# A change to a kernel

A Trainium2 kernel in raw Bass. Each change is traced through the code before it is run; then its result is given, and at the end why.

## The inputs

From the reference program:

~~~python
kernel_name = 'mk_conv_attn_hybrid_d4_conv_nchw512_r4_bdd4ac'
~~~

The reference program's inputs, by name, type and shape:

~~~text
x: float32 [2, 128, 16, 16]
L0_conv_wq: float32 [16, 128]
L0_conv_bq: float32 [16]
L0_conv_wk: float32 [16, 128]
L0_conv_bk: float32 [16]
L0_conv_wv: float32 [128, 128]
L0_conv_bv: float32 [128]
L0_conv_gamma_pos: float32 [1]
L0_conv_gamma_chan: float32 [1]
L0_conv_alpha: float32 [1]
L0_conv_beta: float32 [1]
L1_conv_weight: float32 [128, 128, 3, 3]
L1_conv_bias: float32 [128]
L1_conv_mask_weight: float32 [128]
L1_conv_filter: float32 [128, 1]
L2_attn_W_Q: float32 [128, 128]
L2_attn_b_Q: float32 [128]
L2_attn_W_K: float32 [128, 128]
L2_attn_b_K: float32 [128]
L2_attn_W_V: float32 [128, 128]
L2_attn_b_V: float32 [128]
L2_attn_W_O: float32 [128, 128]
L2_attn_b_O: float32 [128]
L2_ffn_Wr: float32 [8, 128]
L2_ffn_br: float32 [8]
L2_ffn_W1: float32 [8, 128, 256]
L2_ffn_b1: float32 [8, 256]
L2_ffn_W2: float32 [8, 256, 128]
L2_ffn_b2: float32 [8, 128]
L3_attn_l_in_w: float32 [384, 128]
L3_attn_l_in_b: float32 [384]
L3_attn_l_out_w: float32 [128, 128]
L3_attn_l_out_b: float32 [128]
L3_attn_g_in_w: float32 [384, 128]
L3_attn_g_in_b: float32 [384]
L3_attn_g_out_w: float32 [128, 128]
L3_attn_g_out_b: float32 [128]
L3_attn_ffn_w1: float32 [512, 128]
L3_attn_ffn_b1: float32 [512]
L3_attn_ffn_w2: float32 [128, 512]
L3_attn_ffn_b2: float32 [128]
L3_attn_ln1_g: float32 [128]
L3_attn_ln1_b: float32 [128]
L3_attn_ln2_g: float32 [128]
L3_attn_ln2_b: float32 [128]
L3_ffn_gate_w: float32 [128, 16]
L3_ffn_routing_bias: float32 [16]
L3_ffn_w1: float32 [16, 128, 1365]
L3_ffn_w2: float32 [16, 128, 1365]
L3_ffn_w3: float32 [16, 1365, 128]
L3_ffn_sw1: float32 [128, 1365]
L3_ffn_sw2: float32 [128, 1365]
L3_ffn_sw3: float32 [1365, 128]
~~~

## The kernel

This version passes the check below. Parts that the changes do not touch are left out, as marked.

~~~python
from contextlib import ExitStack
import concourse.bass as bass
from concourse import mybir
F32 = mybir.dt.float32
BF16 = mybir.dt.bfloat16
F32R = mybir.dt.float32r
ALU = mybir.AluOpType
ACT = mybir.ActivationFunctionType
AX = mybir.AxisListType
C = 128
B = 2
SIDE = 16
# ... lines 13 to 25 left out
SLOTS = 128
HALF = SLOTS // 2
# ... lines 28 to 30 left out
MIN_PAIRS = 7
MAX_PAIRS = 20
NI = MAX_PAIRS + 2
STEPS3 = 2 * NI
ROW_ID, ROW_WEIGHT, ROW_EXPERT, ROW_W = C, C + 1, C + 1 + K3, C + 1 + 2 * K3
# ... lines 36 to 84 left out
    before = [ROWS4 * v + q + 1 for v in range(u) for q in range(ROWS4) if UNIT_BANKS[v][q] == UNIT_BANKS[u][r]]
# ... lines 86 to 88 left out
def build(nc, x_in, conv_w, taps_w, att_w, experts2_w, b2_w, l3_w, rows_w, sw1_in, sw2_in, sw3_in, w1_in, w2_in, w3_in, sorted_rows, out):
    with ExitStack() as ctx:
        sems = {}
        def sem(name):
            if name not in sems:
                sems[name] = ctx.enter_context(nc.semaphore(name))
            return sems[name]
        def sb(name, shape, dt=F32):
            return ctx.enter_context(nc.sbuf_tensor(name, shape, dt))
# ... lines 98 to 117 left out
        bank = [ctx.enter_context(nc.psum_tensor(f"bank{i}", [128, 512], F32)) for i in range(8)]
# ... lines 119 to 137 left out
        ident = sb("ident", [128, 128])
# ... lines 139 to 155 left out
        blank = sb("blank", [128, ROW_W])
# ... lines 157 to 197 left out
        token_rows = sb("token_rows", [128, NT, ROW_W])
# ... lines 199 to 206 left out
        nothing = sb("nothing", [1, 1])
# ... lines 208 to 245 left out
        p_edge = sb("p_edge", [128, B, EDGE_K])
        p_edgeT = sb("p_edgeT", [128, B, EDGE])
        nmax3 = late("early", [128, NT, HALVES, 128])
        p3 = room("keys", [128, 2, ROWS4, 512])
        o3 = late("early", [128, 2, 512])
        rd3 = sb("rd3", [128, 16])
        ob3 = late("early", [128, B, 2, 2, PIX])
        hf3 = room("keys", [128, FT, N])
        lg3 = sb("lg3", [128, NT, E3])
        m3 = sb("m3", [128, NT])
        NS = len(STREAMS)
        e3 = sb("e3", [128, NT, K3])
        s3 = sb("s3", [128, NT])
        lgm3 = sb("lgm3", [128, NT, K3])
        best = sb("best", [128, NT, 8])
        best_at = sb("best_at", [128, NT, 8], mybir.dt.uint32)
        best_no = token_rows[:, :, ROW_EXPERT:ROW_EXPERT + K3]
        same = room("mixture", [128, NT, K3, E3])
        chosen = sb("chosen", [128, NT, E3])
        chosen_bf = sb("chosen_bf", [128, NT, E3], BF16)
        place = sb("place", [128, NT, K3])
        place_of = sb("place_of", [128, NT, E3])
        pick = sb("pick", [128, 2, NT, SLOTS])
        place_blocks = sb("place_blocks", [128, NT, K3])
        run_base = sb("run_base", [128, NS, RUN])
        in_run = room("mixture", [128, NT * K3, NS * RUN])
        chosen_no = sb("chosen_no", [128, NT * K3])
        row_base = sb("row_base", [128, NT * K3])
        row_no = sb("row_no", [128, NT * K3], mybir.dt.int32)
        halves = sb("halves", [128, E3])
        keys3 = sb("keys3", [128, E3])
        keys_left = sb("keys_left", [128, E3])
        ranked = sb("ranked", [128, E3])
        placed = room("mixture", [128, E3, E3])
        run_key = sb("run_key", [128, NS * RUN])
        run_halves = sb("run_halves", [128, NS, RUN])
        run_expert = sb("run_expert", [128, NS, RUN])
        run_next = sb("run_next", [128, NS, RUN - 1])
        run_end = sb("run_end", [128, NS, RUN])
        reach = room("mixture", [128, NS, NI, RUN - 1])
        moved = room("mixture", [128, NS, NI, RUN - 1])
        past = room("mixture", [128, NS, NI])
        longest = sb("longest", [128, 2])
        plan = sb("plan", [128, 2, 2, NI, 2])
        plan_int = sb("plan_int", [1, 2, 2, NI, 2], mybir.dt.int32)
        pairs = sb("pairs", [128, 2])
        pairs_int = sb("pairs_int", [1, 2], mybir.dt.int32)
        w1 = [[sb(f"w1_0{x}", [128, H_PAD]) for x in range(2)], [late("late", [128, H_PAD]) for x in range(2)]]
        w2 = [[sb(f"w2_0{x}", [128, H_PAD]) for x in range(2)], [late("late", [128, H_PAD]) for x in range(2)]]
        w3 = [[sb(f"w3_0{x}", [128, HT, C]) for x in range(2)], [late("late", [128, HT, C]) for x in range(2)]]
        silu = room("mixture", [128, 2, 512])
        hs = room("mixture", [128, 3, N])
        he = room("mixture", [128, 2, HT, SLOTS])
# ... lines 299 to 304 stand in the diff
        slot_weight = sb("slot_weight", [128, 2])
        slot_weights = sb("slot_weights", [128, K3])
        slot_expert = sb("slot_expert", [128, NI * 2])
        block = ctx.enter_context(nc.Block())
        @block.sync
        def _(sp):
            sp.dma_start(x0[:], x_in.rearrange("b c n -> c b n")).then_inc(sem("x_in"), 16)
            sp.dma_start(rows[:], rows_w.partition_broadcast(128)).then_inc(sem("rows_in"), 16)
            sp.dma_start(taps[:], taps_w).then_inc(sem("taps_in"), 16)
            sp.dma_start(att[:], att_w).then_inc(sem("att_in"), 16)
            sp.dma_start(b2[:], b2_w).then_inc(sem("b2_in"), 16)
            sp.dma_start(l3[:], l3_w).then_inc(sem("l3_in"), 16)
            for p in range(STEPS2):
                sp.dma_start(ew2[p][:], experts2_w[p, :, :]).then_inc(sem(f"ew2_in{p}"), 16)
            sp.wait_ge(sem("masks_made"), 1)
            sp.dma_start(sorted_rows.rearrange("k p w -> p k w"), blank[:].unsqueeze(1).broadcast_to([128, STEPS3, ROW_W]))\
                .then_inc(sem("rows_blank"), 16)
            for e in range(STEPS2, E2):
                p = e % STEPS2
                sp.wait_ge(sem("expert2_mm"), CREDIT + e - STEPS2 + 1)
                sp.dma_start(ew2[p][:], experts2_w[e, :, :]).then_inc(sem(f"ew2_in{p}"), 16)
            def load_up(p, x, a1, a2):
                sp.dma_start(w1[p][x][:, 0:H3], a1).then_inc(sem(f"up_in{p}{x}"), 16)
                sp.dma_start(w2[p][x][:, 0:H3], a2).then_inc(sem(f"up_in{p}{x}"), 16)
            def load_down(p, x, a3):
                sp.dma_start(w3[p][x][:, :, :].rearrange("p t d -> p (t d)"), a3).then_inc(sem(f"down_in{p}{x}"), 16)
            load_up(0, 0, sw1_in, sw2_in)
            load_down(0, 0, sw3_in)
            def up_weights(e):
                return (w1_in[bass.ds(e, 1), :, :].rearrange("e c h -> c (e h)"),
                        w2_in[bass.ds(e, 1), :, :].rearrange("e c h -> c (e h)"))
            def down_weights(e):
                return w3_in[bass.ds(e, 1), :, :].rearrange("e p h -> p (e h)")
            def expert(k, x):
                return sp.value_load(plan_int[0:1, 0, x, :, :].rearrange("a i l -> a (i l)")[:, bass.ds(k, 1)],
                                     min_val=0, max_val=E3 - 1)
            def is_other(k, x):
                return sp.value_load(plan_int[0:1, 1, x, :, :].rearrange("a i l -> a (i l)")[:, bass.ds(k, 1)],
                                     min_val=0, max_val=1)
            sp.wait_ge(sem("plan_ready"), 1)
            first = [expert(0, x) for x in range(2)]
            for x in range(2):
                load_up(1, x, *up_weights(first[x]))
            for x in range(2):
                load_down(1, x, down_weights(first[x]))
            second = [expert(1, x) for x in range(2)]
            load_up(0, 1, *up_weights(second[1]))
            load_down(0, 1, down_weights(second[1]))
            sp.wait_ge(sem("sb_mm"), HT)
# ... lines 354 to 364 stand in the diff
                sp.wait_ge(sem("b3_mm"), 3 * k)
                load_rows(p, k)
                for x in range(2):
                    with sp.If(other[x] > 0):
                        load_up(p, x, *up_weights(e[x]))
                    with sp.If(other[x] < 1):
                        sp.sem_inc(sem(f"up_in{p}{x}"), 32)
                sp.wait_ge(sem("down_mm"), k + 1)
                sp.sem_inc(sem("down_seen"), 1)
                for x in range(2):
                    with sp.If(other[x] > 0):
                        load_down(p, x, down_weights(e[x]))
                    with sp.If(other[x] < 1):
                        sp.sem_inc(sem(f"down_in{p}{x}"), 16)
            sp.wait_ge(sem("pairs_ready"), 1)
            n_pairs = sp.value_load(pairs_int[0:1, 0:1], min_val=MIN_PAIRS, max_val=MAX_PAIRS)
            with sp.Fori(1, n_pairs) as i:
                load_step(1, 2 * i)
                load_step(0, 2 * i + 1)
            single = sp.value_load(pairs_int[0:1, 1:2], min_val=0, max_val=1)
            with sp.If(single > 0):
                load_step(1, 2 * n_pairs)
            with sp.If(single < 1):
                load_rows(1, 2 * n_pairs)
            sp.wait_ge(sem("out_ready"), 1)
            sp.dma_start(out.rearrange("b c n -> c b n"), outT[:]).then_inc(sem("out_stored"), 16)
            sp.wait_ge(sem("out_stored"), 16)
        @block.gpsimd
        def _(pool):
            def select(out, pattern, base, mult, op, fill):
                return nc.gpsimd.affine_select(out=out, in_=out, compare_op=op, fill=fill, base=base, pattern=pattern,
                                               channel_multiplier=mult)
            made = [0]
            def make(ins):
                made[0] += 1
                ins.then_inc(sem("pool_step"), 1)
                pool.wait_ge(sem("pool_step"), made[0])
            nc.gpsimd.memset(ones_bf[:], 1.0).then_inc(sem("ones_bf_made"), 1)
            make(nc.gpsimd.memset(ident[:], 0.0))
            make(select(ident[:], [[-1, 128]], 0, 1, ALU.not_equal, 1.0))
            make(nc.gpsimd.memset(eps[:], EPS))
            nc.gpsimd.memset(ones[:], 1.0).then_inc(sem("ident_made"), 1)
            nc.gpsimd.memset(pad[:], 0.0).then_inc(sem("pad_made"), 1)
            g = group_mean[:].rearrange("p (g c) -> p g c", c=GROUP)
            make(nc.gpsimd.memset(group_mean[:], 1.0 / GROUP))
            make(select(g, [[-GROUP, C // GROUP], [0, GROUP]], 0, 1, ALU.is_ge, 0.0))
            make(select(g, [[GROUP, C // GROUP], [0, GROUP]], GROUP - 1, -1, ALU.is_ge, 0.0))
            nc.gpsimd.iota(ramp[:], pattern=[[1, SIDE]], base=1, channel_multiplier=0,
                           allow_small_or_imprecise_dtypes=True).then_inc(sem("group_made"), 1)
            g = head_block[:].rearrange("p (g c) -> p g c", c=HD)
            make(nc.gpsimd.memset(head_block[:], 1.0))
            make(select(g, [[-HD, HEADS], [0, HD]], 0, 1, ALU.is_ge, 0.0))
            make(select(g, [[HD, HEADS], [0, HD]], HD - 1, -1, ALU.is_ge, 0.0))
# ... lines 418 to 434 left out
            make(nc.gpsimd.tensor_copy(ident_bf[:], ident[:]))
# ... lines 436 to 444 left out
            make(nc.gpsimd.iota(stream_at[:], pattern=[[HALF, 2], [SLOTS, 2], [0, RUN]], base=0, channel_multiplier=0,
# ... lines 446 to 451 left out
            pool.sem_inc(sem("masks_made"), 1)
# ... lines 453 to 461 left out
            pool.sem_inc(sem("values_made"), 1)
# ... lines 463 to 466 left out
            pool.sem_inc(sem("values_made"), 1)
            pool.wait_ge(sem("rows_blank"), 16)
            pool.wait_ge(sem("row_no_ready"), 1)
            every_row = sorted_rows.rearrange("k p w -> (k p) w")
            for t in range(NT):
                for c in range(K3):
                    at = t * K3 + c
                    nc.gpsimd.indirect_dma_start(every_row, bass.IndirectOffsetOnAxis(ap=row_no[:, at:at + 1], axis=0),
                                                 token_rows[:, t, :], None).then_inc(sem("rows_sorted"), 16)
        @block.tensor
        def _(pe):
            mm = nc.tensor.matmul
            tr = nc.tensor.transpose
# ... lines 480 to 483 left out
            pe.sem_inc(sem("expert2_mm"), CREDIT)
            pe.sem_inc(sem("down_mm"), 1)
            pe.sem_inc(sem("scatter_mm"), 1)
            pe.sem_inc(sem("b3_mm"), len(GROUPS))
# ... lines 488 to 495 left out
            for t in range(NT):
                last = tr(bank[3][:, 128 * t:128 * t + 128], xf[:, 128 * t:128 * t + 128], ident[:])
# ... lines 498 to 515 left out
            for b in range(B):
                keep_warm(7, WARM_ATTEND0[b])
                pe.wait_ge(sem("p0_ready"), 4 * b + 4)
                for j in range(2):
                    for t in range(2):
                        last = tr(bank[b][:, j * PIX + 128 * t:j * PIX + 128 * t + 128],
                                  p0[:, b, t, 128 * j:128 * j + 128], ident[:])
                last.then_inc(sem("p0T_mm"), 1)
            pe.wait_ge(sem("pc_ready"), B)
            for b in range(B):
                last = tr(bank[2][:, C * b:C * b + C], pc[:, b, :], ident[:])
# ... lines 527 to 545 left out
            def turn_x2(b):
                pe.wait_ge(sem("x2_ready"), b + 1)
                for t in range(2):
                    last = tr(bank[7 if b else 3][:, 128 * t:128 * t + 128], x2[:, b, 128 * t:128 * t + 128], ident[:])
# ... lines 550 to 560 left out
            def ln_transpose(k, b, spare):
                keep_warm(spare, WARM_NORM[k])
                for t in range(NT):
                    pe.wait_ge(sem("y_ready"), NT * turn_of(k) + t + 1)
                    tr(bank[b + t // 2][:, 128 * (t % 2):128 * (t % 2) + 128], y[k][:, t, :], ident[:]).then_inc(sem("yT_mm"), 1)
# ... lines 566 to 584 left out
            for t in range(NT):
                pe.wait_ge(sem("kqb_ready"), t // 2 + 1)
                last = mm(bank[1][:, 128 * t:128 * t + 128], kqb[:, t // 2, :], ident[:], start=False,
# ... lines 588 to 590 left out
            for b in range(B):
                pe.wait_ge(sem("ek_ready"), b + 1)
                for t in range(2):
                    last = tr(bank[3][:, (2 * b + t) * 128:(2 * b + t) * 128 + 128], ek[:, b, 128 * t:128 * t + 128],
                              ident[:])
# ... lines 596 to 605 left out
            for t in range(NT):
                last = tr(bank[3][:, 128 * t:128 * t + 128], eq[:, t, :], ident[:])
# ... lines 608 to 619 left out
            for t in range(NT):
                last = mm(bank[7][:, 128 * t:128 * t + 128],
                          rden2[:, t, :, :].rearrange("p h c -> p (h c)"), ident[:],
# ... lines 623 to 665 left out
            for t in range(NT):
                last = tr(bank[0][0:E2, 128 * t:128 * t + 128], comb2[:, t, :], ident[:])
# ... lines 668 to 706 left out
            def score(to, s, half, r, one, other, n, first):
                rows4 = slice(32 * r, 32 * r + 32)
                return mm(to, one[s][half][rows4, first[0]:first[0] + 128], other[s][half][rows4, first[1]:first[1] + n],
# ... lines 710 to 736 left out
            def turn_maxima(s, half):
# ... lines 738 to 741 left out
                for t in range(NT):
                    last = tr(bank[5 if s else half][:, 128 * t:128 * t + 128], nmax3[:, t, half, :], ident[:])
# ... lines 744 to 779 left out
            def turn_edges():
                pe.wait_ge(sem("edge3_ready"), B)
                for b in range(B):
                    last = tr(bank[7][0:EDGE_K, 128 + EDGE * b:128 + EDGE * b + EDGE], p_edge[0:EDGE, b, :],
                              ident[0:EDGE, 0:EDGE])
# ... lines 785 to 800 left out
            def attend_local(u, a):
# ... lines 802 to 810 left out
                for w, (start, first, end) in enumerate(WINDOWS):
                    for i in range(ROWS4):
# ... lines 813 to 815 left out
                        else:
                            part = 128 * (w + a) - start
                            keys, p = slice(0, 128), p3[:, u % 2, i, part + first:part + end]
                        last = mm(to[r:r + 32, a * PIX + first:a * PIX + end], vl[keys, b * len(WINDOWS) + w, h, :], p,
# ... lines 820 to 878 left out
                images_product(bank[1 + f], c3("ffn1")[:, 128 * f:128 * f + 128], LN_MID3).then_inc(sem("ff3_mm"), 1)
            for b in range(B):
                for f in range(FT):
                    pe.wait_ge(sem("hf3_ready"), f + 1)
                    for t in range(2):
                        token = b * PIX + 128 * t
                        last = mm(bank[0 if b else 6][:, 128 * t:128 * t + 128], hf3[:, f, token:token + 128],
                                  c3("ffn2")[:, C * f:C * f + C], start=(f == 0 and t == 0),
                                  stop=(f == FT - 1 and t == 1), skip_group_check=True)
                last.then_inc(sem("ffn3_mm"), 1)
            keep_warm(1, WARM_NORM[LN_END3])
            pe.wait_ge(sem("lmv_ready"), LN_FFN3 + 1)
            for q in range(NT):
                mm(bank[7][:, 128 * q:128 * q + 128], t5[:, q, :], ident[:], start=(q == 0), stop=False,
                   skip_group_check=True)
            ln_transpose(LN_FFN3, 5, spare=1)
            yt = yT[LN_FFN3]
            for t in range(NT):
                wait_turned(LN_FFN3, t // 2)
                last = mm(bank[4][:, E3 * t:E3 * t + E3], yt[:, 128 * t:128 * t + 128], c3("gate"), start=True, stop=True)
            last.then_inc(sem("route_mm"), 1)
            def shared_up(t):
                if t >= 2:
                    pe.wait_ge(sem("hs_ready"), t - 1)
                if t == 0:
                    pe.wait_ge(sem("up_in00"), 32)
                mm(bank[t % 2][:, :], w1[0][0][:, 128 * t:128 * t + 128], yt[:], start=True, stop=True)\
                    .then_inc(sem("sa_mm"), 1)
                mm(bank[2 + t % 2][:, :], w2[0][0][:, 128 * t:128 * t + 128], yt[:], start=True, stop=True)\
                    .then_inc(sem("sb_mm"), 1)
            def shared_down(t):
                m = 128 if t < HT - 1 else H_LAST
                if t == 0:
                    pe.wait_ge(sem("down_in00"), 16)
                pe.wait_ge(sem("hs_ready"), t + 1)
                return mm(bank[7][:, :], w3[0][0][0:m, t, :], hs[0:m, t % 3, :], start=False, stop=False,
                          skip_group_check=True)
            def places():
                pe.wait_ge(sem("chosen_ready"), 1)
                flat = chosen_bf[:].rearrange("p t e -> p (t e)")
                mm(bank[6][:, 0:NT * E3], earlier_bf[:], flat, start=True, stop=False, skip_group_check=True)
                for t in range(NT - 1):
                    mm(bank[6][:, E3 * (t + 1):E3 * NT].rearrange("p (t e) -> p t e", e=E3), ones_bf[:],
                       chosen_bf[:, t, :].unsqueeze(1).broadcast_to([128, NT - 1 - t, E3]),
                       start=False, stop=False, skip_group_check=True)
                for t in range(NT):
                    last = mm(bank[6][:, E3 * NT:E3 * NT + E3], ones_bf[:], chosen_bf[:, t, :],
                              start=False, stop=(t == NT - 1), skip_group_check=True)
                last.then_inc(sem("places_mm"), 1)
            def gather_first(k):
                pe.wait_ge(sem("pick_ready"), 2 * k + 2)
                for t in range(NT):
# ... lines 931 to 939 stand in the diff
            for t in range(HT):
                shared_up(t)
                if t == 1:
                    places()
                if t == HT - 1:
                    for k in range(2):
                        gather_first(k)
                if t >= 1:
                    shared_down(t - 1).then_inc(sem("shared_down"), 1)
# ... lines 949 to 956 stand in the diff
                    count = uses + (p == 0 and x == 0)
                    pe.wait_ge(sem(f"up_in{p}{x}"), 32 * count)
                pe.wait_ge(sem("xe_ready"), k + 1)
                for g, (t0, t1) in enumerate(GROUPS):
                    slot = (3 * (1 - p) + g) % 2
                    pe.wait_ge(sem("he_ready"), 3 * k + g + 1)
                    for w, b, name in ((w1, slot, "a3_mm"), (w2, 2 + slot, "b3_mm")):
                        for t in range(t0, t1):
                            for x in range(2):
                                to = SLOTS * (t - t0) + HALF * x
                                for r in (0, HALF):
                                    last = mm(bank[b][r:r + HALF, to:to + HALF],
                                              w[p][x][:, 128 * t + r:128 * t + r + HALF],
# ... lines 970 to 977 stand in the diff
                for x in range(2):
                    pe.wait_ge(sem(f"down_in{p}{x}"), 16 * (uses + (p == 0 and x == 0)))
                for t in range(HT):
                    for g, (t0, _) in enumerate(GROUPS):
                        if t == t0:
                            pe.wait_ge(sem("he_ready"), CREDIT + 3 * k + g + 1)
                    m = 128 if t < HT - 1 else H_LAST
                    for x in range(2):
                        r = HALF * x
                        last = mm(bank[5][r:r + HALF, 0:C], he[0:m, p, t, r:r + HALF], w3[p][x][0:m, t, :],
                                  start=(t == 0), stop=(t == HT - 1), tile_position=(0, r))
                last.then_inc(sem("down_mm"), 1)
            n_pairs = pe.value_load(pairs_int[0:1, 0:1], min_val=MIN_PAIRS, max_val=MAX_PAIRS)
            with pe.Fori(0, n_pairs) as i:
                compute(1, 2 * i, i + 1)
                compute(0, 2 * i + 1, i + 1)
            single = pe.value_load(pairs_int[0:1, 1:2], min_val=0, max_val=1)
            with pe.If(single > 0):
                compute(1, 2 * n_pairs, n_pairs + 1, last_step=True)
                pe.wait_ge(sem("ye_ready"), 2 * n_pairs + 2)
                scatter(1).then_inc(sem("out_mm"), 1)
            with pe.If(single < 1):
                pe.wait_ge(sem("ye_ready"), 2 * n_pairs + 1)
                scatter(0).then_inc(sem("out_mm"), 1)
        @block.scalar
        def _(act):
            nc.scalar.dma_start(conv[:], conv_w).then_inc(sem("conv_in"), 16)
            act.wait_ge(sem("ident_made"), 1)
            nc.scalar.activation(nothing[:], ones[0:1, 0:1], ACT.Exp).then_inc(sem("table_loaded"), 1)
            act.wait_ge(sem("table_loaded"), 1)
            act.sem_inc(sem("h2_ready"), 2 * CREDIT)
            def copy(dst, src):
                return nc.scalar.activation(dst, src, ACT.Copy)
            act.wait_ge(sem("conv_in"), 16)
            act.wait_ge(sem("project0_mm"), 1)
            nc.scalar.activation(q0[:], bank[0][0:C8, :], ACT.Identity, bias=cc("bq")[0:C8, :]).then_inc(sem("qk0_ready"), 1)
            act.wait_ge(sem("project0_mm"), 3)
            copy(x0T[:].rearrange("p t c -> p (t c)"), bank[3][:, :]).then_inc(sem("x0T_ready"), 1)
            for b in range(B):
                act.wait_ge(sem("nmax0_ready"), b + 1)
                for t in range(2):
                    nc.scalar.activation(p0[:, b, t, :], bank[4 + b][:, PIX * t:PIX * t + PIX], ACT.Exp,
                                         bias=nmax0[:, b, t:t + 1], accum_out=sum0[:, b, t:t + 1])\
                        .then_inc(sem("exp0"), 1)
            act.wait_ge(sem("minc_ready"), 1)
            for b in range(B):
                nc.scalar.activation(pc[:, b, :], bank[6][:, C * b:C * b + C], ACT.Exp, bias=minc[:, b:b + 1], scale=-1.0,
                                     accum_out=sumc[:, b:b + 1]).then_inc(sem("expc"), 1)
            for b in range(B):
                act.wait_ge(sem("p0T_mm"), b + 1)
                copy(p0T[:, b, :, :].rearrange("p t n -> p (t n)"), bank[b][:, :]).then_inc(sem("p0T_ready"), 1)
            nc.scalar.activation(nothing[:], ones[0:1, 0:1], ACT.Abs_reciprocal_sqrt).then_inc(sem("table_loaded"), 1)
# ... lines 1030 to 1126 left out
            def activate(p, k):
                for g, (t0, t1) in enumerate(GROUPS):
                    slot = (3 * (1 - p) + g) % 2
                    n = SLOTS * (t1 - t0)
# ... lines 1131 to 1139 left out
            n_pairs = act.value_load(pairs_int[0:1, 0:1], min_val=MIN_PAIRS, max_val=MAX_PAIRS)
            with act.Fori(0, n_pairs) as i:
# ... lines 1142 to 1144 left out
            with act.If(single > 0):
                activate(1, 2 * n_pairs)
        @block.vector
        def _(dve):
# ... lines 1149 to 1152 left out
            def note(ins):
                done[0] += 1
                ins.then_inc(sem("dve_step"), 1)
            def settle(ins=None):
                if ins is not None:
                    note(ins)
                dve.wait_ge(sem("dve_step"), done[0])
            def flat(x):
                return x.rearrange("p a b -> p (a b)")
            dve.sem_inc(sem("y2_added"), CREDIT)
            dve.sem_inc(sem("he_ready"), CREDIT)
            dve.sem_inc(sem("ye_ready"), 1)
            dve.sem_inc(sem("spread_ready"), 1)
            dve.wait_ge(sem("conv_in"), 16)
            note(tt(mix[:, 0:1], cc("alpha"), cc("gamma_pos"), ALU.mult))
            note(tt(mix[:, 1:2], cc("beta"), cc("gamma_chan"), ALU.mult))
            note(stt(mix[:, 2:3], cc("alpha"), 1.0, cc("beta"), ALU.add, ALU.add))
            settle(stt(mask_w[:], cc("filter"), 1.0, cc("mask_weight"), ALU.is_equal, ALU.mult))
            note(ts(mask_w[:], mask_w[:], -2.0 / (SIDE - 1), None, ALU.mult))
            dve.wait_ge(sem("project0_mm"), 2)
            ts(k0[:], bank[1][0:C8, :], cc("bk")[0:C8, :], None, ALU.add).then_inc(sem("qk0_ready"), 1)
            dve.wait_ge(sem("rows_in"), 16)
# ... lines 1175 to 1197 left out
            for b in range(B):
# ... lines 1199 to 1201 left out
                note(nc.vector.bn_aggr(gmv[:, b, :], gst[:, b, :]))
            settle()
            dve.sem_inc(sem("moments_ready"), 1)
            dve.wait_ge(sem("group_made"), 1)
            for b in range(B):
                grid = x1[:, b, :].rearrange("p (h w) -> p h w", h=SIDE)
                note(nc.vector.tensor_reduce(sums[:, 0, b, :], grid, AX.X, ALU.add))
                note(nc.vector.tensor_reduce(sums[:, 1, b, :], grid.rearrange("p h w -> p w h"), AX.X, ALU.add))
            dve.wait_ge(sem("group_mm"), 1)
            note(tt(gdev[:], gmv[:, :, 0], bank[0][:, 0:B], ALU.subtract))
# ... lines 1212 to 1214 left out
            note(nc.vector.tensor_reduce(total[:], sums[:, 0, :, :], AX.X, ALU.add))
# ... lines 1216 to 1220 left out
            note(stt(total[:], gm[:], -float(PIX), total[:], ALU.mult, ALU.add))
            note(stt(moment[:], gm[:].unsqueeze(1).broadcast_to([128, 2, B]), -float(SIDE * sum(range(SIDE + 1))),
# ... lines 1223 to 1230 left out
            for b in range(B):
                note(ts(gn[:, b, :, :].rearrange("p h w -> p (h w)"), x1[:, b, :], gm[:, b:b + 1], gr[:, 2, b:b + 1],
                        ALU.subtract, ALU.mult))
            r = gr[:, 2, :]
            note(tt(moment[:], moment[:], r.unsqueeze(1).broadcast_to([128, 2, B]), ALU.mult))
# ... lines 1236 to 1245 left out
            note(ts(dist[:, 0, :, :], dist[:, 0, :, :], mask_w[:], 1.0, ALU.mult, ALU.add))
# ... lines 1247 to 1259 left out
            def measure(k, src, tiles, gain=None):
                for t in tiles:
                    note(nc.vector.bn_stats(lst[:, t, :], src(t)))
# ... lines 1263 to 1265 left out
                if tiles[-1] == NT - 1:
                    last.then_inc(sem("lmv_ready"), 1)
                    dve.wait_ge(sem("lmv_ready"), k + 1)
                    note(ts(lve[:, k, :], lmv[:, k, :, 1], EPS, None, ALU.add))
                else:
                    settle(last)
                if gain is not None:
                    for t in tiles:
                        note(stt(z3[:, t, :], src(t), lmv[:, k, t, 0:1], gain, ALU.subtract, ALU.mult))
            def normalise(k, src, gain=None, shift=None, out=None, measured=0):
# ... lines 1276 to 1279 left out
                for t in range(NT):
# ... lines 1281 to 1287 left out
                    else:
                        note(ins)
# ... lines 1290 to 1328 left out
            note(tt(t2[:], t2[:], row("bO", NT), ALU.add))
# ... lines 1330 to 1347 left out
            def compare(x, cmp, n):
                other = x[:].unsqueeze(2).broadcast_to([128, NT, n, n])
                own = x[:].unsqueeze(3).broadcast_to([128, NT, n, n])
                note(tt(tiles(cmp[:, 0, :, :], n), other, own, ALU.is_gt))
# ... lines 1352 to 1370 left out
            for part in (spread, ye_hi, ye_lo):
                note(ts(part[:, 0, :], slot_no[:, 0:part.shape[2]], 0.0, None, ALU.mult))
            with dve.Fori(0, E2 // STEPS2) as i:
                for p in range(STEPS2):
# ... lines 1375 to 1377 left out
                    for t in range(NT):
                        last = stt(t4[:, t, :], bank[2 + p % 2][:, 128 * t:128 * t + 128],
                                   comb2[:, t, bass.ds(e, 1)], t4[:, t, :], ALU.mult, ALU.add)
                    last.then_inc(sem("t4_added"), 1)
                    dve.wait_ge(sem("t4_added"), e + 2)
                    dve.sem_inc(sem("y2_added"), 1)
# ... lines 1384 to 1464 left out
            note(tt(u3[:], u3[:], row("l_out_b", NT), ALU.add))
# ... lines 1466 to 1475 left out
            note(tt(t4[:], t4[:], row("ln2_b", NT), ALU.add))
# ... lines 1477 to 1486 left out
            for t in range(NT):
                note(nc.vector.max(best[:, t, :], lg3[:, t, :]))
# ... lines 1489 to 1491 left out
            def choose_experts():
                for t in range(NT):
                    note(nc.vector.max_index(best_at[:, t, :], best[:, t, :], lg3[:, t, :]))
                settle()
                settle(nc.vector.tensor_copy(best_no, best_at[:, :, 0:K3]))
                note(nc.vector.tensor_copy(chosen_no[:].rearrange("p (t c) -> p t c", c=K3), best_at[:, :, 0:K3]))
# ... lines 1498 to 1507 left out
            def weigh():
# ... lines 1509 to 1511 left out
                note(tt(token_rows[:, :, ROW_WEIGHT:ROW_WEIGHT + K3], e3[:],
                        s3[:].unsqueeze(2).broadcast_to([128, NT, K3]), ALU.mult))
            def find_places():
# ... lines 1515 to 1522 left out
                note(stt(place[:], place_blocks[:], float(2 * SLOTS - HALF), place[:], ALU.mult, ALU.add))
            def choose_first(k, x):
                e = dve.value_load(plan_int[0:1, 0, x, 0, k:k + 1], min_val=0, max_val=E3 - 1)
                tt(pick[:, k, :, HALF * x:HALF * x + HALF], slot_no[:, 0:HALF].unsqueeze(1).broadcast_to([128, NT, HALF]),
                   place_of[:, :, bass.ds(e, 1)].broadcast_to([128, NT, HALF]), ALU.is_equal).then_inc(sem("pick_ready"), 1)
            def copy_first(k):
                dve.wait_ge(sem("first_rows_mm"), k + 1)
                nc.vector.tensor_copy(slot_rows[:, 1 - k, :], bank[5 + k][:, 0:ROW_W]).then_inc(sem("first_rows_in"), 1)
            def find_rows():
                settle(tt(run_base[:], run_end[:], run_halves[:], ALU.subtract))
                settle(stt(run_base[:], run_base[:], float(2 * SLOTS), stream_at[:], ALU.mult, ALU.add))
                settle(tt(in_run[:], chosen_no[:].unsqueeze(2).broadcast_to([128, NT * K3, NS * RUN]),
                          flat(run_expert[:]).unsqueeze(1).broadcast_to([128, NT * K3, NS * RUN]), ALU.is_equal))
                settle(tt(in_run[:], in_run[:], flat(run_base[:]).unsqueeze(1).broadcast_to([128, NT * K3, NS * RUN]),
                          ALU.mult))
                settle(nc.vector.tensor_reduce(row_base[:], in_run[:], AX.X, ALU.add))
                tt(row_no[:], row_base[:], flat(place[:]), ALU.add).then_inc(sem("row_no_ready"), 1)
            def rank_experts():
                dve.wait_ge(sem("places_mm"), 1)
                settle(ts(halves[:], bank[6][:, E3 * NT:E3 * NT + E3], 1.0 / HALF, (HALF - 1) / (2.0 * HALF), ALU.mult, ALU.add))
                settle(ts(halves[:], halves[:], ROUND, ROUND, ALU.add, ALU.subtract))
                settle(stt(keys3[:], halves[:], float(E3), minus_expert[:], ALU.mult, ALU.add))
                settle(nc.vector.max(ranked[:, 0:8], keys3[:]))
                settle(nc.vector.match_replace(keys_left[:], ranked[:, 0:8], keys3[:], -float(2 * E3)))
                settle(nc.vector.max(ranked[:, 8:E3], keys_left[:]))
                settle(tt(placed[:], order[:], ranked[:].unsqueeze(1).broadcast_to([128, E3, E3]), ALU.mult))
                settle(nc.vector.tensor_reduce(run_key[:], placed[:], AX.X, ALU.add))
            def lay_runs():
                n, k = flat(run_halves[:]), flat(run_expert[:])
                settle(ts(n, run_key[:], 1.0 / E3, (E3 - 1) / (2.0 * E3), ALU.mult, ALU.add))
                settle(ts(n, n, ROUND, ROUND, ALU.add, ALU.subtract))
                note(stt(k, n, float(E3), run_key[:], ALU.mult, ALU.subtract))
                note(nc.vector.tensor_copy(run_end[:, :, 0], run_halves[:, :, 0]))
                settle(tt(run_end[:, :, 1], run_halves[:, :, 0], run_halves[:, :, 1], ALU.add))
                note(tt(run_next[:], run_expert[:, :, 1:RUN], run_expert[:, :, 0:RUN - 1], ALU.subtract))
                settle(tt(run_end[:, :, 2], run_end[:, :, 1], run_halves[:, :, 2], ALU.add))
                note(tt(run_end[:, :, 3], run_end[:, :, 2], run_halves[:, :, 3], ALU.add))
                settle(tt(reach[:], slot_no[:, 0:NI].unsqueeze(1).unsqueeze(3).broadcast_to([128, NS, NI, RUN - 1]),
                          run_end[:, :, 0:RUN - 1].unsqueeze(2).broadcast_to([128, NS, NI, RUN - 1]), ALU.is_ge))
            def by_stream(q):
                return plan[:, q, :, :, :].rearrange("p x i l -> p x l i")
            def streams(v):
                return v.rearrange("p (x l) i -> p x l i", x=2)
            def plan_experts():
                settle(tt(moved[:], reach[:], run_next[:].unsqueeze(2).broadcast_to([128, NS, NI, RUN - 1]), ALU.mult))
                settle(nc.vector.tensor_reduce(past[:], moved[:], AX.X, ALU.add))
                settle(tt(by_stream(0), streams(past[:]), streams(run_expert[:, :, 0:1]).broadcast_to([128, 2, 2, NI]),
                          ALU.add))
                settle(tt(plan[:, 1, :, 1:NI, :], plan[:, 0, :, 1:NI, :], plan[:, 0, :, 0:NI - 1, :], ALU.not_equal))
                settle(nc.vector.tensor_copy(plan_int[:].rearrange("p q x i l -> p (q x i l)"),
                                             plan[0:1, :, :, :, :].rearrange("p q x i l -> p (q x i l)")))
                dve.sem_inc(sem("plan_ready"), 1)
            def count_pairs():
                for x in range(2):
                    part = slice(HALF * x, HALF * x + HALF)
                    note(nc.vector.tensor_copy(slot_expert[part, :], plan[part, 0, x, :, :].rearrange("p i l -> p (i l)")))
                settle(tt(longest[:], run_end[:, 0:2, RUN - 1], run_end[:, 2:4, RUN - 1], ALU.max))
                note(stt(pairs[:, 0:1], longest[:, 0:1], -1.0, longest[:, 1:2], ALU.add, ALU.max))
# ... lines 1581 to 1591 stand in the diff
            def spread_slots(p, k):
# ... lines 1593 to 1599 stand in the diff
                    n = SLOTS * (t1 - t0)
                    dve.wait_ge(sem("b3_mm"), len(GROUPS) + 3 * k + g + 1)
                    dve.wait_ge(sem("silu_ready"), 3 * k + g + 1)
                    tt(he[:, p, t0:t1, :].rearrange("p t s -> p (t s)"), bank[2 + slot][:, 0:n], silu[:, slot, 0:n],
                       ALU.mult).then_inc(sem("he_ready"), 1)
# ... lines 1605 to 1611 stand in the diff
            note(nc.vector.memset(plan[:, 1, :, 0:1, :], 0.0))
            choose_experts()
            weigh()
            shared(0)
            rank_experts()
            shared(1)
            lay_runs()
            shared(2)
            plan_experts()
            shared(3)
            find_places()
            shared(4)
            find_rows()
            shared(5)
            count_pairs()
            for k in range(2):
                for x in range(2):
                    choose_first(k, x)
                    shared(6 + 2 * k + x)
            for k in range(2):
# ... lines 1632 to 1644 stand in the diff
    import numpy as np
    a = {k: np.asarray(v) for k, v in inputs.items()}
    def pack(at, n, parts):
        out = np.zeros((128, n), np.float32)
        for name, (first, count) in at.items():
            v = parts[name]
            out[0:v.shape[0], first:first + count] = v
        return out
    def col(v, n=1):
        return v.reshape(n, -1).T
    def scalar(v):
        return np.broadcast_to(v.reshape(1, 1), (128, 1))
    conv = pack(CONV_AT, CONV_N, {
        "wq": a["L0_conv_wq"].T, "wk": a["L0_conv_wk"].T, "wv": a["L0_conv_wv"].T,
        "bq": col(a["L0_conv_bq"]), "bk": col(a["L0_conv_bk"]),
        "gamma_pos": scalar(a["L0_conv_gamma_pos"]), "gamma_chan": scalar(a["L0_conv_gamma_chan"]),
        "alpha": scalar(a["L0_conv_alpha"]), "beta": scalar(a["L0_conv_beta"]),
        "conv_bias": col(a["L1_conv_bias"]), "mask_weight": col(a["L1_conv_mask_weight"]),
        "filter": a["L1_conv_filter"].reshape(C, 1)})
    att = pack(ATT_AT, ATT_N, {
        "WQ": a["L2_attn_W_Q"].T, "WK": a["L2_attn_W_K"].T, "WV": a["L2_attn_W_V"].T, "WO": a["L2_attn_W_O"].T,
        "bQ": col(a["L2_attn_b_Q"]), "bK": col(a["L2_attn_b_K"]), "Wr": a["L2_ffn_Wr"].T})
    experts2 = np.concatenate([
        a["L2_ffn_W1"], a["L2_ffn_W2"].reshape(E2, 2, 128, C).transpose(0, 2, 1, 3).reshape(E2, 128, 2 * C),
        a["L2_ffn_b1"].reshape(E2, 2, 128).transpose(0, 2, 1)], axis=2)
    def spread_heads(v):
        out = np.zeros((2, 4, 32, v.shape[1]), np.float32)
        out[:, :, 0:HD, :] = v.reshape(2, 4, HD, v.shape[1])
        return out.reshape(2, 128, v.shape[1]).transpose(1, 0, 2).reshape(128, 2 * v.shape[1])
    def by_halves(v):
        return spread_heads(v).reshape(128, 2, v.shape[1]).transpose(2, 1, 0).reshape(v.shape[1], 2 * 128)
    parts = {"ffn1": a["L3_attn_ffn_w1"].T,
             "ffn2": a["L3_attn_ffn_w2"].T.reshape(FT, 128, C).transpose(1, 0, 2).reshape(128, FT * C),
             "ffn_b1": col(a["L3_attn_ffn_b1"], FT), "gate": a["L3_ffn_gate_w"]}
    for s in "gl":
        w, b = a[f"L3_attn_{s}_in_w"], a[f"L3_attn_{s}_in_b"]
        parts |= {f"{s}_in": np.concatenate([by_halves(w[0:C]), by_halves(w[C:2 * C]), w[2 * C:].T], axis=1),
                  f"{s}_out": spread_heads(a[f"L3_attn_{s}_out_w"].T), f"{s}_bq": spread_heads(b[0:C].reshape(C, 1)),
                  f"{s}_bk": spread_heads(b[C:2 * C].reshape(C, 1))}
    l3 = pack(L3_AT, L3_N, parts)
    def by_partition(w):
        tall = np.zeros((w.shape[0], HT * 128, C), np.float32)
        tall[:, 0:H3, :] = w
        return tall.reshape(w.shape[0], HT, 128, C).transpose(0, 2, 1, 3).reshape(w.shape[0], 128, HT * C)
    rows = {"bv": "L0_conv_bv", "bV": "L2_attn_b_V", "bO": "L2_attn_b_O", "br": "L2_ffn_br", "g_out_b": "L3_attn_g_out_b",
            "l_out_b": "L3_attn_l_out_b", "ffn_b2": "L3_attn_ffn_b2", "ln1_g": "L3_attn_ln1_g",
            "ln1_b": "L3_attn_ln1_b", "ln2_g": "L3_attn_ln2_g", "ln2_b": "L3_attn_ln2_b",
            "routing_bias": "L3_ffn_routing_bias"}
    return {
        "x": a["x"].reshape(B, C, PIX),
        "conv": conv,
        "taps": a["L1_conv_weight"].transpose(1, 2, 3, 0).reshape(C, 9, C),
# ... lines 1697 to 1705 left out
def kernel(**inputs):
# ... lines 1707 to 1713 left out
    sorted_rows = nc.dram_tensor("sorted_rows", (STEPS3, SLOTS, ROW_W), F32, kind="Internal").ap()
    build(nc, *args, sorted_rows, out)
    got = run_bass_kernel_spmd(nc, [arrays], core_ids=[0])
    return got.results[0]["out"].reshape(B, C, SIDE, SIDE)
~~~

## The check

Each version is built for the chip and then run in the instruction-level simulator with its race detector on. The run must end, and the outputs must be finite and agree with the reference within bounds. A version can fail by a data race, a semaphore race, a deadlock, NaN or inf, wrong values, a read of memory that it has not written, or a refusal by the build. The simulator fills memory that was never written with NaN and refuses most reads of bytes that still belong to an earlier tile. The race detector takes semaphore waits and drains, with what follows from them, as order. Queue order serves between TensorE's matmuls and transposes, except in the row-tile case below; on another engine it does not order a compute instruction's write after an earlier compute instruction's read, whatever the distance. It also counts as data races, when nothing orders them, two engines on one PSUM bank and 32-partition quadrant, reads included; two matmuls from different row tiles of one tiling mode into one bank and quadrant; and two Pool instructions in which different Q7 cores both read or both write the same 16 partitions, the cores being counted from each operand's start partition. A wait on an engine's compute instruction covers its earlier compute instructions. Most reads of SBUF or PSUM bytes last written under another tensor's name are refused, padding included.

## Change 1, to the kernel above

~~~diff
--- before.py
+++ after.py
@@ -299,6 +299,7 @@
         xe = room("mixture", [128, 2, SLOTS])
         outT = room("mixture", [128, B, PIX])
         slot_rows = sb("slot_rows", [128, 2, ROW_W])
+        slot_blocks = sb("slot_blocks", [128, 2, C])
         spread = sb("spread", [128, 2, N], F32R)
         ye_hi = sb("ye_hi", [128, 2, C], F32R)
         ye_lo = sb("ye_lo", [128, 2, C], F32R)
@@ -354,11 +355,17 @@
             load_up(0, 0, *up_weights(second[0]))
             sp.wait_ge(sem("down_mm"), 2)
             load_down(0, 0, down_weights(second[0]))
+            def load_blocks(p, rows_of):
+                for j in range(C // 32):
+                    sp.dma_start(slot_blocks[32 * j:32 * j + 32, p, :].rearrange("s (i c) -> s i c", c=32),
+                                 rows_of[:, 32 * j:32 * j + 32].rearrange("(i s) c -> s i c", s=32))\
+                        .then_inc(sem(f"rows_in{p}"), 16)
             def load_rows(p, k):
                 sp.wait_ge(sem("spread_ready"), k)
                 sp.wait_ge(sem("rows_sorted"), 16 * NT * K3)
-                sp.dma_start(slot_rows[:, p, :], sorted_rows[bass.ds(k, 1), :, :].rearrange("k p w -> (k p) w"))\
-                    .then_inc(sem(f"rows_in{p}"), 16)
+                rows_of = sorted_rows[bass.ds(k, 1), :, :].rearrange("k p w -> (k p) w")
+                load_blocks(p, rows_of)
+                sp.dma_start(slot_rows[:, p, C:ROW_W], rows_of[:, C:ROW_W]).then_inc(sem(f"rows_in{p}"), 16)
             def load_step(p, k):
                 e = [expert(k, x) for x in range(2)]
                 other = [is_other(k, x) for x in range(2)]
@@ -931,9 +938,8 @@
                     last = mm(bank[5 + k][:, 0:ROW_W], pick[:, k, t, :], token_rows[:, t, :], start=(t == 0),
                               stop=(t == NT - 1))
                 last.then_inc(sem("first_rows_mm"), 1)
-            def turn_rows(p, k, uses):
-                pe.wait_ge(sem(f"rows_in{p}"), 16 * uses)
-                tr(bank[4][:, 0:SLOTS], slot_rows[:, p, 0:C], ident[:]).then_inc(sem("xe_mm"), 1)
+            def turn_rows(p):
+                tr(bank[4][:, SLOTS * p:SLOTS * p + SLOTS], slot_rows[:, p, 0:C], ident[:]).then_inc(sem("xe_mm"), 1)
             def scatter(p):
                 mm(bank[7][:, :], ye_hi[:, p, :], spread[:, p, :], start=False, stop=False, skip_group_check=True)
                 return mm(bank[7][:, :], ye_lo[:, p, :], spread[:, p, :], start=False, stop=False, skip_group_check=True)
@@ -949,8 +955,9 @@
             pe.wait_ge(sem("values_made"), 2)
             pe.wait_ge(sem("first_rows_in"), 2)
             for p in range(2):
-                pe.sem_inc(sem(f"rows_in{p}"), 16)
-            turn_rows(1, 0, 1)
+                pe.sem_inc(sem(f"rows_in{p}"), 16 * (C // 32 + 1))
+            for p in range(2):
+                turn_rows(1 - p)
             shared_down(HT - 1).then_inc(sem("down_mm"), 1)
             def compute(p, k, uses, last_step=False):
                 for x in range(2):
@@ -970,8 +977,6 @@
                                               xe[:, p, HALF * x:HALF * x + HALF], start=True, stop=True,
                                               tile_position=(0, r))
                         last.then_inc(sem(name), 1)
-                if not last_step:
-                    turn_rows(1 - p, k + 1, uses + (p == 0))
                 pe.wait_ge(sem("ye_ready"), k + 1)
                 pe.wait_ge(sem("spread_ready"), k + 1)
                 scatter(1 - p).then_inc(sem("scatter_mm"), 1)
@@ -1581,11 +1586,14 @@
                 settle(tt(pairs[:, 1:2], longest[:, 0:1], longest[:, 1:2], ALU.is_gt))
                 settle(nc.vector.tensor_copy(pairs_int[:], pairs[0:1, :]))
                 dve.sem_inc(sem("pairs_ready"), 1)
-            def copy_tokens(p, k, first=False):
-                dve.wait_ge(sem("xe_mm"), k + 1)
-                if not first:
+            def copy_tokens(p, k, uses=1, first=False):
+                if first:
+                    dve.wait_ge(sem("xe_mm"), 1)
+                    nc.vector.tensor_copy(xe[:, p, :], bank[4][:, SLOTS * p:SLOTS * p + SLOTS])
+                else:
                     dve.wait_ge(sem("ye_ready"), k)
-                nc.vector.tensor_copy(xe[:, p, :], bank[4][:, 0:SLOTS])
+                    dve.wait_ge(sem(f"rows_in{p}"), 16 * (C // 32 + 1) * uses)
+                    nc.vector.transpose(xe[:, p, :], slot_blocks[:, p, :])
                 stt(slot_weights[:], slot_rows[:, p, ROW_EXPERT:ROW_EXPERT + K3], slot_expert[:, bass.ds(k, 1)],
                     slot_rows[:, p, ROW_WEIGHT:ROW_WEIGHT + K3], ALU.is_equal, ALU.mult,
                     accum_out=slot_weight[:, p:p + 1]).then_inc(sem("xe_ready"), 1)
@@ -1593,7 +1601,7 @@
                 dve.wait_ge(sem("scatter_mm"), k + 1)
                 ts(spread[:, p, :], slot_no[:, 1:N + 1], slot_rows[:, p, ROW_ID:ROW_ID + 1], None, ALU.is_equal)\
                     .then_inc(sem("spread_ready"), 1)
-            def multiply(p, k, last_step=False):
+            def multiply(p, k, uses, last_step=False):
                 dve.wait_ge(sem("down_mm"), k + 1)
                 for g, (t0, t1) in enumerate(GROUPS):
                     slot = (3 * (1 - p) + g) % 2
@@ -1605,7 +1613,7 @@
                     if g == 0:
                         spread_slots(p, k)
                 if not last_step:
-                    copy_tokens(1 - p, k + 1)
+                    copy_tokens(1 - p, k + 1, uses + (p == 0))
                 dve.wait_ge(sem("ye_hi_ready"), k + 1)
                 stt(ye_lo[:, p, :], bank[5][:, 0:C], slot_weight[:, p:p + 1], ye_hi[:, p, :], ALU.mult, ALU.subtract)\
                     .then_inc(sem("ye_ready"), 1)
@@ -1632,13 +1640,16 @@
                 copy_first(k)
             shared(10)
             copy_tokens(1, 0, first=True)
+            dve.wait_ge(sem("xe_mm"), 2)
+            note(nc.vector.transpose(slot_blocks[:, 0, :], bank[4][:, 0:SLOTS]))
+            settle()
             n_pairs = dve.value_load(pairs_int[0:1, 0:1], min_val=MIN_PAIRS, max_val=MAX_PAIRS)
             with dve.Fori(0, n_pairs) as i:
-                multiply(1, 2 * i)
-                multiply(0, 2 * i + 1)
+                multiply(1, 2 * i, i + 1)
+                multiply(0, 2 * i + 1, i + 1)
             single = dve.value_load(pairs_int[0:1, 1:2], min_val=0, max_val=1)
             with dve.If(single > 0):
-                multiply(1, 2 * n_pairs, last_step=True)
+                multiply(1, 2 * n_pairs, n_pairs + 1, last_step=True)
             dve.wait_ge(sem("out_mm"), 1)
             nc.vector.tensor_copy(flat(outT[:]), bank[7][:, :]).then_inc(sem("out_ready"), 1)
 def launch_arrays(inputs):
~~~

### Trace

1. Hunks in order.
 - New SBUF tensor `slot_blocks` [128, 2, C], 1 KiB per partition.
 - SP: `load_blocks`, four DMAs of 32 partitions from `sorted_rows`. The `slot_rows` load is narrowed to columns C:ROW_W. All five increment `rows_in{p}` by 16.
 - PE: `turn_rows(p)` loses its `rows_in` wait and writes bank 4 columns SLOTS*p to SLOTS*p+SLOTS.
 - PE: the start increment becomes 16 * 5 = 80 on each `rows_in{p}`. `turn_rows(1)` and `turn_rows(0)` are issued back to back.
 - PE: the turn inside `compute` is removed.
 - DVE: `copy_tokens` has a first form (`xe_mm` 1, copy from bank 4) and a later form (`rows_in{p}`, 32x32 transpose from `slot_blocks`).
 - DVE: `multiply` takes `uses`. A start-up transpose of bank 4 columns 0:128 goes into `slot_blocks[:, 0, :]`.

2. Does the block layout give the right `xe`? The DMA sets `slot_blocks[32j+s, p, 32i+c] = rows[32i+s, 32j+c]`. The Trainium skill's Vector engine page says that the DVE transposes each 32x32 block independently in a 4x4 grid. Block (j, i) therefore becomes `xe[32j+c, 32i+s] = rows[32i+s, 32j+c]`, which is the full transpose that PE used to make. For k = 1, bank 4 holds the full transpose; it is block-transposed into `slot_blocks[:, 0, :]` and block-transposed again into `xe`, which restores it. The values agree.

3. Are the operands legal? Each DMA destination has dim 0 of 32 partitions, then i and c inside the partition row, so no later dim steps partitions. Source runs are 32 fp32, 128 bytes. `slot_blocks` is F32, as are the banks. `xe` comes from `room`, whose definition is left out, but no dtype is passed. The start-up transpose has one PSUM input and an SBUF output; VectorE may read PSUM. The Trainium skill does not list a DVE transpose with a PSUM source among its paths, nor forbid it. No refusal is visible.

4. Do the `rows_in` counts match? Each p starts with 80 from PE.
 - i = 0: `multiply(1, 0, 1)` calls `copy_tokens(0, 1, 1)`, wait `rows_in0` >= 80, met by PE's increment.
 - `multiply(0, 1, 1)` calls `copy_tokens(1, 2, 2)`, wait `rows_in1` >= 160: PE's 80 plus five DMAs of `load_rows(1, 2)`.
 - i = 3: `multiply(1, 6, 4)` waits `rows_in0` >= 320 for k = 7: PE's 80 plus loads 3, 5 and 7, 240. Equal.
 - i = n-1: `multiply(0, 2n-1, n)` waits `rows_in1` >= 80(n+1): PE's 80 plus loads 2, 4, ..., 2n, which are n loads. The last comes from `load_step(1, 2 * n_pairs)` or `load_rows(1, 2 * n_pairs)`. Equal.
 No starvation.

5. Can other increments meet such a wait? Every wait asks for the full sum of the five DMAs. The next load of the same p, k+2, waits `spread_ready` >= k+2. With the credit of 1, that needs `spread_slots` of step k, which DVE issues after it passed the wait for load k. PE's 80 precedes the first load in `load_step(1, 2)`, because that one waits `b3_mm` >= 6: 3 credits plus the 3 increments of `compute(1, 0)`, issued after the 80. No increment is loose.

6. Can a DMA overwrite `slot_blocks[:, p]` or `slot_rows[:, p]` while DVE reads it? `load_rows(p, k)` waits `spread_ready` >= k, so `spread_slots(p, k-2)` is complete. That follows `copy_tokens(p, k-2)` on DVE, and a wait on an engine's compute instruction covers its earlier compute instructions. PE now reads `slot_rows[:, p, 0:C]` only at the start, and the DMAs no longer write those columns. Closed.

7. Who writes the new bytes before their first read? `slot_blocks[:, 0, :]` is written by the start-up transpose, then `settle()`. `slot_blocks[:, 1, :]` comes from the four DMAs of `load_rows(1, 2)` and is first read at k = 2. `slot_rows` comes from `copy_first` for k = 0 and 1. Closed by these writers.

8. `xe` reuse: `copy_tokens(1-p, k+1)` waits `ye_ready` >= k+1. With the credit of 1 this means that `ye_lo` of step k-1 ran. That instruction sits behind `ye_hi_ready` and reads bank 5's product, and the same `multiply(p, k)` has also waited for step k's `b3_mm` before it. PE matmuls complete in program order, so step k-1's reads of `xe[:, 1-p]` are over. Closed.

9. Who touches bank 4 at the start? PE issues:
 - `tr(bank[4][:, 128:256], slot_rows[:, 1, 0:C], ...)`, `xe_mm` = 1;
 - `tr(bank[4][:, 0:128], slot_rows[:, 0, 0:C], ...)`, `xe_mm` = 2.
 Nothing stands between them: the loop is `for p in range(2): turn_rows(1 - p)`, and the new `turn_rows` has no wait.
 DVE issues `dve.wait_ge(sem("xe_mm"), 1)`, then `nc.vector.tensor_copy(xe[:, p, :], bank[4][:, 128:256])` with p = 1. Only after `copy_tokens` comes `dve.wait_ge(sem("xe_mm"), 2)`.

10. Does anything else order that DVE read with the second transpose? The value 1 reports only the first transpose, so the second may be in flight. Just before `copy_tokens` DVE runs `shared(10)`, whose body is left out. The shared products are issued by `shared_up(t)`, ahead of the turns on PE, so their counts cannot report the second turn. In the other direction, PE's waits before the turns are `values_made` 2 and `first_rows_in` 2, the latter from `copy_first`, which precedes this read on DVE. The next PE waits, in `shared_down(HT - 1)` and `compute`, stand after the second turn. Neither direction is ordered.

11. Do disjoint columns save it? The columns differ (128:256 against 0:128), but both lie in bank 4: 256 fp32 take 1 KiB of its 2 KiB, on all 128 partitions. The Trainium skill's PSUM page says that a different address in the same bank and quadrant still collides, and it tells authors to guard by bank and quadrant. The check counts the pair as a data race. In the old code the next turn into bank 4 came inside `compute`, after `pe.wait_ge(sem("xe_ready"), k + 1)`, hence after DVE's read; moving the turn up removed that protection.

12. The start-up transpose itself waits `xe_mm` 2 and has no PE write to bank 4 behind it in the printed lines, since the turn in `compute` is gone. The steady loop shows no fault.

13. Forecast: layout, counts and reuse hold. The fault is the pair of DVE's first `tensor_copy` from bank 4 and PE's `turn_rows(0)` into the same bank, all four quadrants, with no order in either direction. It is unordered on every schedule and comes before the routed loop starts. A data race should be reported; a refusal of the PSUM-source transpose is a small remaining possibility.

Verdict before the run: it fails with a data race (chance of passing: 5 in 100).

### Result

The version failed with a data race.

~~~text
PsumBankConflict: PSUM bank conflict (core 0): DVE READ(bank4) and the earlier PE WRITE(bank4) both use PSUM bank 4, partitions 0-31, and nothing orders them: the earlier instruction is PE instruction #714 and engine DVE is only synchronized with PE instructions through #713.
Prior Instruction I-1820 :  PE Matmult out=[dt.float32@bank4_set:[[512, 128], [1, 128]]] in=[dt.float32@ident_set:[[128, 128], [1, 128]], dt.float32@slot_rows_set:[[274, 128], [1, 128]]] start_tensor_calc=True stop_tensor_calc=True is_transpose=True tile_size=(128, 128) tile_position=(0, 0)  update:S[xe_mm]++1
Current Instruction I-3528 : DVE TensorCopy wait:S[xe_mm]>=1 out=[dt.float32@shared_room_set+6888:[[13312, 128], [1, 128]]] in=[dt.float32@bank4_set+128:[[512, 128], [1, 128]]] 
~~~

## Trying a fix

Steps 9 to 11 found this. PE #714 is `turn_rows(0)` writing bank 4 columns 0:128; DVE I-3528 reads columns 128:256 after `xe_mm` >= 1, hence covered only through #713. The first copy must wait for both turns, count 2.

~~~diff
--- before.py
+++ after.py
@@ -1589,5 +1589,5 @@
             def copy_tokens(p, k, uses=1, first=False):
                 if first:
-                    dve.wait_ge(sem("xe_mm"), 1)
+                    dve.wait_ge(sem("xe_mm"), 2)
                     nc.vector.tensor_copy(xe[:, p, :], bank[4][:, SLOTS * p:SLOTS * p + SLOTS])
                 else:
~~~

PE issues both turns back to back with no wait between them, so count 2 is reached without DVE's help and no deadlock arises. It covers both bank 4 writes before either DVE read, and the printed loop never writes bank 4 again. The totals of `rows_in` and the reuse of `slot_blocks` hold. A refusal in the simulator or wrong values from the start-up `transpose` out of PSUM, hidden until now, remain the main risk. Chance of passing: 88 in 100.

The patched version passed the check.

The run confirms that count 2 orders both turns before DVE's first read, and that the start-up `transpose` from PSUM builds and gives agreeing values; the patched version was not run on a chip. The patch cures the fault. Count 2 is not reached wholly without DVE: both turns stand behind `first_rows_in` 2, which DVE's `copy_first` raises, but that comes before the new wait on DVE, so no cycle arises. The patch gives up the overlap of DVE's first copy with `turn_rows(0)` and makes the later wait for 2 redundant. Holding `turn_rows(0)` behind a PE wait for `xe_ready` 1 is another place to mend, untested.

## Why change 1 failed

The rule comes from the check and the Trainium skill's PSUM page: two engines on one bank and 32-partition quadrant must be ordered, whatever the address.

In the passing kernel the second turn stood in `compute`, behind `pe.wait_ge(sem("xe_ready"), k + 1)`, so DVE had already read bank 4.

On a chip the PSUM page has overlapping accesses raise `PSUM_COLLISION` and spoil reads; whether these two overlap in time was not run.

The trace in hindsight. Steps 9 to 11 decided it, and they hold. Recounting agrees: 80 per `rows_in` use, 320 at `multiply(1, 6, 4)`, and 80(n+1) at the last trip. The message names exactly the pair that step 13 forecast. The patched version keeps the block loads, the counts and the start-up transpose from PSUM, so step 3's doubt about a refusal is settled for the build and the simulator; a chip was not run. Step 10 leans on the left-out body of `shared`, and step 3 on the left-out `room`.

To carry over. When a change moves a second PSUM write ahead of the wait that used to follow the first one's read, check every read in that bank and quadrant against both writes. Between two engines, separate columns in one bank and quadrant are no protection.
